# A change to a kernel

A Trainium2 kernel in Tile for eight cores. Each change is traced through the code before it is run; then its result is given, and at the end why.

## The inputs

From the reference program:

~~~python
kernel_name = 'mk_xattn_seq_d1_seqx_r2_8ccbed'
~~~

The reference program's inputs, by name, type and shape, before any split over the cores:

~~~text
x: bfloat16 [32, 512, 512]
ctx_1024: bfloat16 [32, 512, 512]
L0_xattn_q_norm_g: bfloat16 [512]
L0_xattn_q_norm_b: bfloat16 [512]
L0_xattn_kv_norm_g: bfloat16 [512]
L0_xattn_kv_norm_b: bfloat16 [512]
L0_xattn_Wq: bfloat16 [512, 512]
L0_xattn_Wk: bfloat16 [512, 512]
L0_xattn_Wv: bfloat16 [512, 512]
L0_xattn_Wo: bfloat16 [512, 512]
L0_xattn_bo: bfloat16 [512]
~~~

## The kernel

This version passes the check below.

~~~python
from contextlib import ExitStack
import concourse.bass as bass
import concourse.tile as tile
from concourse import mybir
from concourse.libnrt import (
    PhysicalAddress,
    get_dma_mask_from_physical,
    logical_to_physical_core_id,
)
from concourse.masks import make_identity
AF = mybir.ActivationFunctionType
ALU = mybir.AluOpType
ET = mybir.EngineType
BF = mybir.dt.bfloat16
F32 = mybir.dt.float32
NB = 4
EPS = 1e-5
SCALE = 1.0 / (32.0**0.5)
P = "L0_xattn_"
def input_shard_spec():
    return {}
class Timeline:
    LAT = 0.2
    def __init__(self, misc_bufs):
        self.t = dict(PE=0.0, ACT=0.0, DVE=0.0, POOL=0.0)
        self.ready = {}
        self.misc = [0.0] * misc_bufs
        self.mi = 0
        self.s = [0.0] * 3
        self.si = 0
    def run(self, eng, cost, dep=0.0):
        self.t[eng] = max(self.t[eng], dep) + cost
        return self.t[eng]
    def at(self, needs):
        t = 0.0
        for n in needs:
            if n not in self.ready:
                return None
            t = max(t, self.ready[n])
        return t
    def misc_next(self):
        return self.misc[self.mi % len(self.misc)]
    def misc_done(self, t):
        self.misc[self.mi % len(self.misc)] = t
        self.mi += 1
def kernel(tc, ins, outs):
    nc = tc.nc
    x, ctx, out = ins["x"], ins["ctx_1024"], outs[0]
    flat = lambda t: t.flatten().rearrange("(p f) -> p f", p=128)
    by_rank = out.rearrange("(r b) (p n) d -> b p r (n d)", b=NB, n=4)
    recv_d = nc.dram_tensor("recv_d", [3, 7, 128, 2048], BF)
    with (
        tc.sbuf_pool(name="const", bufs=1) as cp,
        tc.sbuf_pool(name="work", bufs=1) as wp,
        tc.psum_pool(name="psum", bufs=1) as pp,
        tc.manual_schedule(engines={ET.PE, ET.Activation, ET.DVE, ET.Pool, ET.SP}),
        ExitStack() as stack,
    ):
        xs = [cp.tile([128, 4, 512], BF, name=f"x{b}") for b in range(NB)]
        W = {n: cp.tile([128, 4, 512], BF, name=n) for n in ("Wq", "Wk", "Wv", "Wo")}
        gb_raw = cp.tile([128, 4, 4], BF, name="gb_raw")
        gb = cp.tile([128, 4, 4], F32, name="gb")
        bo = cp.tile([128, 512], BF, name="bo")
        ident = cp.tile([128, 128], BF, name="ident")
        part = cp.tile([128, 128], BF, name="part")
        zero = cp.tile([128, 512], BF, name="zero")
        neghalf = cp.tile([128, 4], F32, name="neghalf")
        recv = cp.tile([128, 7, 2048], BF, name="recv")
        rs = cp.tile([128, NB, 64], F32, name="rs")
        cs = {}
        pid_s = nc.sync.partition_id() * NB
        def batch(t, b):
            return t[bass.ds(pid_s + b, 1)].rearrange("o p d -> (o p) d")
        def load_tok(dst, src):
            nc.sync.dma_start(out=dst[:].rearrange("p n d -> p (n d)"), in_=flat(src))
        def load_ctx(b):
            cs[b] = wp.tile([128, 4, 512], BF, name="c", tag="c", bufs=2)
        def load_w(n):
            nc.sync.dma_start(
                out=W[n][:], in_=ins[P + n][:, :].rearrange("(d p) h -> p d h", p=128)
            )
        nc.vector.memset(zero[:], 0.0)
        nc.vector.memset(neghalf[:], -0.5)
        nc.vector.memset(part[:], 1.0 / 128)
        x0 = batch(x, 0).rearrange("(p n) d -> p n d", n=4)
        for n in range(4):
            nc.sync.dma_start(out=xs[0][:, n, :], in_=x0[:, n, :])
        load_ctx(0)
        c0 = batch(ctx, 0).rearrange("(p n) d -> p n d", n=4)
        for n in range(4):
            nc.sync.dma_start(out=cs[0][:, n, :], in_=c0[:, n, :])
        warm = wp.tile([128, 1], F32, name="warm", tag="warm", bufs=1)
        nc.scalar.activation(warm[:], neghalf[:, 0:1], AF.Exp)
        make_identity(nc, ident[:])
        for k, n in enumerate(("q_norm_g", "q_norm_b", "kv_norm_g", "kv_norm_b")):
            nc.gpsimd.dma_start(
                out=gb_raw[:, k, :].unsqueeze(2),
                in_=ins[P + n][:].rearrange("(d p) -> p d", p=128).unsqueeze(2),
            )
        load_w("Wq")
        load_w("Wk")
        load_w("Wv")
        load_ctx(1)
        load_tok(cs[1], batch(ctx, 1))
        load_tok(xs[1], batch(x, 1))
        load_w("Wo")
        nc.sync.dma_start(out=bo[:], in_=ins[P + "bo"][:].unsqueeze(0).to_broadcast([128, 512]))
        for b in range(2, NB):
            load_tok(xs[b], batch(x, b))
        cc = stack.enter_context(
            tc.collective(
                replica_groups=[list(range(8))],
                shared_outs=[recv_d[:], recv[:]],
                sems=8,
            )
        )
        tl = Timeline(2)
        LAT = tl.LAT
        def misc(shape, dt=F32):
            return pp.tile(shape, dt, name="misc", tag="misc", bufs=2)
        QT, KT, VA, TT, CTX, CTT, H, PT = {}, {}, {}, {}, {}, {}, {}, {}
        mv, rstd, nmr, ve, neg, xn, stats = {}, {}, {}, {}, {}, {}, {}
        def ln_stats(b, which, n):
            src = xs[b] if which == "x" else cs[b]
            key = (b, which)
            if n == 0:
                mv[key] = wp.tile([128, 4, 2], F32, name="mv", tag="mv", bufs=4)
            st = wp.tile([128, 6], F32, name="st", tag="st", bufs=6)
            nc.vector.bn_stats(st[:], src[:, n, :])
            stats[(b, which, n)] = st
            tl.run("DVE", 0.61)
        def ln_aggr(b, which, n):
            nc.vector.bn_aggr(mv[(b, which)][:, n, :], stats.pop((b, which, n))[:])
            tl.run("DVE", 0.08)
        def ln_rstd(b, which, lo=0, hi=4):
            key = (b, which)
            if lo == 0:
                for d, nm in ((rstd, "rstd"), (nmr, "nmr"), (ve, "ve"), (neg, "neg")):
                    d[key] = wp.tile([128, 4], F32, name=nm, tag=nm, bufs=4)
                xn[key] = wp.tile([128, 4, 512], BF, name="xn", tag="xn" + which, bufs=1)
            R = slice(lo, hi)
            nc.vector.tensor_scalar(ve[key][:, R], mv[key][:, R, 1], EPS, None, op0=ALU.add)
            nc.vector.tensor_scalar(neg[key][:, R], mv[key][:, R, 0], -1.0, None, op0=ALU.mult)
            nc.gpsimd.tensor_tensor(rstd[key][:, R], ve[key][:, R], neghalf[:, R], op=ALU.pow)
            nc.gpsimd.tensor_tensor(nmr[key][:, R], neg[key][:, R], rstd[key][:, R], op=ALU.mult)
        def ln_norm(b, which, n, eng):
            key = (b, which)
            src = xs[b] if which == "x" else cs[b]
            if eng == "ACT":
                nc.scalar.activation(
                    xn[key][:, n, :], src[:, n, :], AF.Identity,
                    scale=rstd[key][:, n : n + 1], bias=nmr[key][:, n : n + 1],
                )
            elif eng == "POOL":
                nc.gpsimd.tensor_scalar(
                    xn[key][:, n, :], src[:, n, :],
                    rstd[key][:, n : n + 1], nmr[key][:, n : n + 1],
                    op0=ALU.mult, op1=ALU.add,
                )
            else:
                nc.vector.tensor_scalar(
                    xn[key][:, n, :], src[:, n, :],
                    mv[key][:, n, 0:1], rstd[key][:, n : n + 1],
                    op0=ALU.subtract, op1=ALU.mult,
                )
        def pe(cost, needs):
            return tl.run("PE", cost, max(tl.at(needs) + LAT, tl.misc_next())) + LAT
        def xt_new(b, which):
            TT[(b, which)] = wp.tile([128, 4, 512], BF, name="T" + which, tag="T" + which, bufs=1)
        def xt_pe(b, which, ps, j, d, n):
            nc.tensor.transpose(
                ps[:, j, n * 128 : n * 128 + 128],
                xn[(b, which)][:, n, d * 128 : d * 128 + 128],
                ident[:],
            )
        def xt_evac(b, which, ps, j, d, act=False):
            k = 0 if which == "x" else 2
            g1, b1 = gb[:, k, d : d + 1], gb[:, k + 1, d : d + 1]
            if act:
                nc.scalar.activation(
                    TT[(b, which)][:, d, :], ps[:, j, :], AF.Identity, bias=b1, scale=g1
                )
            else:
                nc.vector.tensor_scalar(
                    TT[(b, which)][:, d, :], ps[:, j, :], g1, b1, op0=ALU.mult, op1=ALU.add
                )
        def job_xt(b, which, d2, needs):
            if d2 == 0:
                xt_new(b, which)
            t = pe(0.55, needs)
            ps = misc([128, 2, 512], BF)
            for j in range(2):
                for n in range(4):
                    xt_pe(b, which, ps, j, d2 * 2 + j, n)
            for j in range(2):
                xt_evac(b, which, ps, j, d2 * 2 + j)
            t = tl.run("DVE", 0.91, t)
            tl.misc_done(t + LAT)
            tl.ready[("T", b, which, d2)] = t
        def evac(dst, src, act=False):
            if act:
                nc.scalar.copy(dst, src)
            else:
                nc.vector.tensor_copy(dst, src)
        def qk(b, which, m, act=False):
            T, w, D = (TT[(b, "x")], "Wq", QT) if which == "q" else (TT[(b, "c")], "Wk", KT)
            D[(b, m)] = wp.tile([128, 512], BF, name=which + "T", tag=which + "T", bufs=6)
            ps = misc([128, 512])
            for d in range(4):
                nc.tensor.matmul(
                    ps[:], W[w][:, d, m * 128 : m * 128 + 128], T[:, d, :],
                    start=(d == 0), stop=(d == 3),
                )
            evac(D[(b, m)][:], ps[:], act)
        def job_qk(b, which, m, needs):
            t = pe(1.06, needs)
            qk(b, which, m)
            t = tl.run("DVE", 0.6, t)
            tl.misc_done(t + LAT)
            tl.ready[(which, b, m)] = t
        def job_v(b, c, needs):
            t = pe(1.06, needs)
            if c == 0:
                VA[b] = wp.tile([128, 4, 16, 33], BF, name="VA", tag="VA", bufs=2)
                nc.gpsimd.memset(VA[b][:, :, :, 32:33], 1.0)
            ps = misc([128, 512])
            for d in range(4):
                nc.tensor.matmul(
                    ps[:], TT[(b, "c")][:, d, c * 128 : c * 128 + 128], W["Wv"][:, d, :],
                    start=(d == 0), stop=(d == 3),
                )
            evac(VA[b][:, c, :, 0:32], ps[:].rearrange("p (h e) -> p h e", h=16))
            t = tl.run("DVE", 0.6, t)
            tl.misc_done(t + LAT)
            tl.ready[("v", b, c)] = t
        def pt_block(b, m, c, hl, n):
            if b < NB - 1:
                t = PT[2 * (4 * b + m) + c // 2].rearrange("p (c h q) -> p c h q", c=2, h=4)
                return t[:, c % 2, hl, n * 128 : n * 128 + 128]
            t = PT[8 * b + 4 * (m // 2) + n].rearrange("p (g c h q) -> p g c h q", g=2, c=4, h=4)
            return t[:, m % 2, c, hl, :]
        def job_av(b, m, ns, needs, ps=None):
            k = len(ns)
            t = pe(0.41 * k, needs)
            ps = misc([128, k, 4, 33]) if ps is None else ps
            if m == 0 and ns[0] == 0:
                CTX[b] = wp.tile([128, 4, 512], BF, name="ctxo", tag="ctxo", bufs=2)
            for i, n in enumerate(ns):
                for hl in range(4):
                    for c in range(4):
                        nc.tensor.matmul(
                            ps[:, i, hl, :],
                            pt_block(b, m, c, hl, n),
                            VA[b][:, c, m * 4 + hl, :],
                            start=(c == 0), stop=(c == 3),
                        )
            r = rs[:, b, m * 16 + ns[0] * 4 : m * 16 + ns[0] * 4 + 4 * k]
            r = r.rearrange("p (n h) -> p n h", n=k)
            nc.vector.reciprocal(r, ps[:, :, :, 32])
            nc.vector.tensor_tensor(
                CTX[b][:, ns[0] : ns[0] + k, m * 128 : m * 128 + 128].rearrange(
                    "p n (h e) -> p n h e", h=4
                ),
                ps[:, :, :, 0:32],
                r.unsqueeze(3).to_broadcast([128, k, 4, 32]),
                op=ALU.mult,
            )
            t = tl.run("DVE", 0.58 if k == 2 else 0.45, t)
            tl.misc_done(t + LAT)
            for n in ns:
                tl.ready[("av", b, m, n)] = t
        def job_ct(b, ms, ns, needs):
            if ms[0] == 0 and ns[0] == 0:
                CTT[b] = wp.tile([128, 4, 512], BF, name="ctt", tag="ctt", bufs=2)
            k = len(ms) * len(ns)
            t = pe(0.07 * k, needs)
            ps = misc([128, len(ms), len(ns), 128], BF)
            for i, m in enumerate(ms):
                for j, n in enumerate(ns):
                    nc.tensor.transpose(
                        ps[:, i, j, :], CTX[b][:, n, m * 128 : m * 128 + 128], ident[:]
                    )
            evac(
                CTT[b][:, ms[0] : ms[0] + len(ms), ns[0] * 128 : (ns[-1] + 1) * 128],
                ps[:].rearrange("p m n q -> p m (n q)"),
            )
            t = tl.run("DVE", 0.07 + 0.066 * k, t)
            tl.misc_done(t + LAT)
            for m in ms:
                for n in ns:
                    tl.ready[("ct", b, m, n)] = t
        def job_wo(b, n, needs):
            if n == 0:
                H[b] = wp.tile([128, 4, 512], BF, name="h", tag="h", bufs=2)
            t = pe(1.06, needs)
            ps = misc([128, 512])
            for m in range(4):
                nc.tensor.matmul(
                    ps[:], CTT[b][:, m, n * 128 : n * 128 + 128], W["Wo"][:, m, :],
                    start=(m == 0), stop=(m == 3),
                )
            nc.vector.tensor_tensor(H[b][:, n, :], ps[:], bo[:], op=ALU.add)
            t = tl.run("DVE", 0.6, t)
            tl.misc_done(t + LAT)
            tl.ready[("h", b, n)] = t
        def gelu(b, lo, hi, src=None):
            nc.scalar.activation(
                H[b][:, lo:hi, :], H[b][:, lo:hi, :] if src is None else src, AF.Gelu
            )
        def finish(b, lo, hi, eng):
            eng.tensor_tensor(
                xs[b][:, lo:hi, :], H[b][:, lo:hi, :], xs[b][:, lo:hi, :], op=ALU.add
            )
            send(b, lo, hi)
        sent = []
        def send(b, lo=0, hi=4):
            sem = cc.sems[len(sent)]
            L, R = lo * 512, hi * 512
            mine = xs[b][:].rearrange("p n d -> p (n d)")[:, L:R]
            if b < NB - 1:
                slot = lambda r: recv_d[b, r - 1][:, L:R]
                full = recv_d[b][:, :, L:R]
            else:
                slot = lambda r: recv[:, r - 1, L:R]
                full = recv[:, :, L:R]
            for arm in tc.SwitchCoreId([ET.Pool, ET.SP], n=256):
                rank = arm.logical % 8
                if rank == 0:
                    total = 0
                    for r in range(1, 8):
                        ph = logical_to_physical_core_id(arm.logical + r, arm.node_id_4)
                        m = get_dma_mask_from_physical(ph, int(arm) % 128)
                        total += bin(m).count("1")
                    if not sent:
                        cc.wait_entry_barrier(synchronizes=[recv_d[:], recv[:]])
                    nc.sync.dma_start(out=flat(out[b])[:, L:R], in_=mine)
                    cc.wait_inc(sem, total, acquire=[full])
                    if b == NB - 1:
                        nc.sync.dma_start(out=by_rank[b][:, 1:8, L:R], in_=full)
                    else:
                        for r in range(1, 8):
                            nc.sync.dma_start(out=flat(out[4 * r + b])[:, L:R], in_=slot(r))
                else:
                    me = int(arm) % 128
                    tgt = logical_to_physical_core_id(
                        arm.logical - arm.logical % 8, arm.node_id_4
                    )
                    pa = PhysicalAddress.from_phys(tgt, node_id=arm.node_id_4)
                    cc.remote_dma(
                        slot(rank), mine,
                        remote_sem=sem,
                        pid=pa.pnc,
                        routing_id=pa.rid,
                        dma_engine_mask=get_dma_mask_from_physical(me, tgt),
                    )
            sent.append(b)
        S = lambda: pp.tile([128, 2, 512], F32, name="S", tag="S", bufs=3)
        def spin(k, ps=None):
            ps = S() if ps is None else ps
            for i in range(k):
                nc.tensor.matmul(ps[:, 0, :], zero[:, 0:128], zero[:], start=True, stop=True)
        def prologue_xt(which):
            xt_new(0, which)
            pair = [misc([128, 2, 512], BF) for _ in range(2)]
            for n in range(4):
                for d in range(4):
                    xt_pe(0, which, pair[d // 2], d % 2, d, n)
            for d in (0, 2, 1, 3):
                xt_evac(0, which, pair[d // 2], d % 2, d, act=(d < 2))
        spin(22)
        for which in ("x", "c"):
            for n in range(4):
                ln_stats(0, which, n)
                if n > 0:
                    ln_aggr(0, which, n - 1)
                if n == 2:
                    ln_rstd(0, which, 0, 2)
                    if which == "x":
                        ln_norm(0, "x", 0, "ACT")
                        ln_norm(0, "x", 1, "POOL")
            ln_aggr(0, which, 3)
            ln_rstd(0, which, 2, 4)
            if which == "x":
                ln_norm(0, "x", 2, "ACT")
                ln_norm(0, "x", 3, "POOL")
        nc.vector.tensor_copy(gb[:], gb_raw[:])
        prologue_xt("x")
        for n in range(4):
            ln_norm(0, "c", n, "DVE")
        spin(1)
        qk(0, "q", 0, act=True)
        prologue_xt("c")
        qk(0, "q", 1, act=True)
        qk(0, "k", 0, act=True)
        for d2 in range(2):
            for w in "xc":
                tl.ready[("T", 0, w, d2)] = 0.0
        tl.ready[("q", 0, 0)] = tl.ready[("q", 0, 1)] = 0.0
        tl.ready[("k", 0, 0)] = 0.7
        for e in ("ACT", "DVE", "POOL"):
            tl.t[e] = 0.0
        GR = 16 * NB
        RING = 6
        sps = {}
        def place(g):
            b, s = divmod(g, 16)
            if b < NB - 1:
                return b, s // 4, None, (s % 4,)
            return b, s // 8 * 2 + s % 2, s % 8 // 2, (0, 1, 2, 3)
        def score_needs(g):
            b, m, qc, ch = place(g)
            needs = [("k", b, m), ("q", b, m)]
            u = g // 2 - RING
            if g % 2 == 0 and u >= 0:
                if u < 8 * (NB - 1):
                    needs.append(("av", u // 8, u // 2 % 4, 3))
                else:
                    needs.append(("av", NB - 1, u // 4 % 2 * 2 + 1, u % 4))
            return needs
        def scores(g):
            b, m, qc, ch = place(g)
            t = max(tl.t["PE"], tl.at(score_needs(g)) + LAT)
            t0 = max(t + 0.11, tl.s[tl.si % 3])
            t1 = max(t0, tl.s[(tl.si + 1) % 3])
            tl.t["PE"] = t1 + 0.4
            tile2 = [S(), S()]
            step = 512 // len(ch)
            if g > GR - 6:
                spin(2, tile2[0])
            for j, c in enumerate(ch):
                for hl in range(4):
                    q0 = 0 if qc is None else qc * 128
                    nc.tensor.matmul(
                        tile2[hl // 2][:, hl % 2, j * step : j * step + step],
                        KT[(b, m)][hl * 32 : hl * 32 + 32, c * 128 : c * 128 + 128],
                        QT[(b, m)][hl * 32 : hl * 32 + 32, q0 : q0 + step],
                        start=True, stop=True,
                    )
            if g % 2 == 0:
                PT[g // 2] = wp.tile([128, 4096], BF, name="PT", tag="PT", bufs=RING)
            for pr in range(2):
                if qc is None:
                    dst = PT[g // 2].rearrange("p (c h q) -> p c h q", c=2, h=4)[
                        :, g % 2, 2 * pr : 2 * pr + 2, :
                    ]
                    src = tile2[pr][:]
                else:
                    dst = PT[g // 2].rearrange("p (g c h q) -> p g h c q", g=2, c=4, h=4)[
                        :, g % 2, 2 * pr : 2 * pr + 2, :, :
                    ]
                    src = tile2[pr][:].rearrange("p h (c q) -> p h c q", c=4)
                nc.scalar.activation(dst, src, AF.Exp, scale=SCALE)
                t = tl.run("ACT", 0.904, (t0 if pr == 0 else t1) + 0.28 + LAT)
                tl.s[tl.si % 3] = t + LAT
                tl.si += 1
            tl.ready[("p", g)] = tl.t["ACT"]
        jobs = []
        def add(due, cost, needs, fn, *args):
            jobs.append((due, len(jobs), cost, needs, lambda: fn(*args, needs)))
        for b in range(NB):
            g0 = 16 * b
            if b > 0:
                for w, dd in (("c", 9), ("x", 7)):
                    old = [("q" if w == "x" else "k", b - 1, 3)]
                    if w == "c":
                        old.append(("v", b - 1, 3))
                    for d2 in range(2):
                        add(g0 - dd + d2, 0.55, [("n", b, w)] + old, job_xt, b, w, d2)
            for m in range(4):
                for which, w, dd in (("k", "c", 3), ("q", "x", 2.5)):
                    if (b, which, m) in ((0, "k", 0), (0, "q", 0), (0, "q", 1)):
                        continue
                    needs = [("T", b, w, 0), ("T", b, w, 1)]
                    i = 4 * b + m - 6
                    if i >= 0:
                        needs.append(("p", 4 * i + 3))
                    add(g0 + (4 * m if b < NB - 1 else m + m // 2 * 6) - dd, 1.06, needs, job_qk, b, which, m)
            for c in range(4):
                needs = [("T", b, "c", 0), ("T", b, "c", 1)]
                if b >= 2:
                    needs.append(("av", b - 2, 3, 3))
                add(g0 + 2 + c + (b == NB - 1) * 3, 1.06, needs, job_v, b, c)
            vs = [("v", b, c) for c in range(4)]
            if b >= 2:
                vs.append(("ct", b - 2, 3, 3))
            if b < NB - 1:
                for m in range(4):
                    e = g0 + 4 * m + 3
                    for n in (0, 2):
                        add(e + 3 + n // 2, 0.82, vs + [("p", e)], job_av, b, m, (n, n + 1))
                    needs = [("av", b, m, 1), ("av", b, m, 3)]
                    if b >= 2:
                        needs.append(("h", b - 2, 3))
                    add(e + 5, 0.28, needs, job_ct, b, (m,), (0, 1, 2, 3))
            else:
                for n in range(4):
                    for m in range(4):
                        e = g0 + 2 * n + m + m // 2 * 6
                        if (m, n) != (3, 3):
                            add(e + 3, 0.41, vs + [("p", e)], job_av, b, m, (n,))
                    if n < 3:
                        needs = [("av", b, m, n) for m in range(4)] + [("h", b - 2, 3)]
                        add(g0 + 13 + 2 * n, 0.28, needs, job_ct, b, (0, 1, 2, 3), (n,))
            for n in range(4 if b < NB - 1 else 3):
                needs = [("ct", b, m, n) for m in range(4)]
                if b >= 2:
                    needs.append(("sent", b - 2))
                due = g0 + 20 + n if b < NB - 1 else g0 + 14 + 2 * n
                add(due, 1.06, needs, job_wo, b, n)
        def ln_tasks():
            for b in range(1, NB):
                for w in "cx":
                    for n in range(4):
                        if w == "c" and n == 0 and b >= 2:
                            while ("n", b - 2, "c") not in tl.ready and b > 2:
                                yield False
                        ln_stats(b, w, n)
                        if n > 0:
                            ln_aggr(b, w, n - 1)
                        yield True
                    ln_aggr(b, w, 3)
                    if b > 1:
                        while ("T", b - 1, w, 1) not in tl.ready:
                            yield False
                    ln_rstd(b, w)
                    t = tl.run("DVE", 0.15)
                    tl.run("POOL", 1.1, t + LAT)
                    for n in range(4):
                        ln_norm(b, w, n, "POOL")
                    tl.ready[("n", b, w)] = tl.run("POOL", 3.0)
                    if w == "c" and b + 1 < NB:
                        load_ctx(b + 1)
                        load_tok(cs[b + 1], batch(ctx, b + 1))
                    yield True
        ln = ln_tasks()
        gelus = [((0, 0, 4), (1, 0, 4)), ((2, 0, 2), (2, 2, 4)), ((3, 0, 1), (3, 1, 2))]
        late = []
        def run_late(limit):
            while late and late[0][0] + LAT <= limit:
                t, bb, lo, hi = late.pop(0)
                tl.run("DVE", 0.07 + 0.27 * (hi - lo), t + LAT)
                finish(bb, lo, hi, nc.vector)
        g = 0
        while g < GR or jobs:
            run_late(max(tl.t["DVE"], tl.t["PE"]))
            while tl.t["DVE"] <= tl.t["PE"] + 0.7 and next(ln, False):
                pass
            if gelus and g < GR:
                h = tl.at([("h", bb, n) for bb, lo, hi in gelus[0] for n in range(lo, hi)])
                if h is not None and h <= tl.t["ACT"] + 0.5:
                    tl.run("ACT", 1.3, h)
                    for bb, lo, hi in gelus.pop(0):
                        t = tl.run("ACT", 0.05 + 0.43 * (hi - lo))
                        gelu(bb, lo, hi)
                        if bb < 2:
                            t = tl.run("POOL", 1.05 * (hi - lo), t + LAT)
                            tl.ready[("sent", bb)] = t
                            finish(bb, lo, hi, nc.gpsimd)
                        else:
                            late.append((t, bb, lo, hi))
                    tl.run("ACT", 1.3)
            now = tl.t["PE"]
            best = None
            if g < GR:
                t = tl.at(score_needs(g))
                if t is not None:
                    st = max(now, t + LAT, tl.s[tl.si % 3], tl.s[(tl.si + 1) % 3] - 0.3)
                    best = (max(st - now - 0.1, 0.0), g, -1, None)
            for job in jobs:
                t = tl.at(job[3])
                if t is None:
                    continue
                st = max(now, t + LAT, tl.misc_next())
                cand = (max(st - now - 0.1, 0.0), job[0], job[1], job)
                if best is None or cand[:3] < best[:3]:
                    best = cand
            if best is None:
                if next(ln, None) is None:
                    raise RuntimeError("schedule stuck")
                continue
            if best[3] is None:
                scores(g)
                g += 1
            else:
                jobs.remove(best[3])
                best[3][4]()
        b = NB - 1
        run_late(1e9)
        todo = [p for group in gelus for p in group] + [(b, 2, 3)]
        for bb, lo, hi in todo:
            gelu(bb, lo, hi)
        for bb, lo, hi in todo[:-1]:
            finish(bb, lo, hi, nc.vector)
        acc = S()[:, 0, :]
        tl.ready.update({("av", b, 3, 3): 0.0})
        job_ct(b, (0, 1, 2), (3,), [])
        nc.tensor.matmul(acc, part[:], bo[:], start=True, stop=False)
        job_av(b, 3, (3,), [], S()[:, 0, 0:132].rearrange("p (o h e) -> p o h e", o=1, h=4))
        for m in range(3):
            nc.tensor.matmul(
                acc, CTT[b][:, m, 384:512], W["Wo"][:, m, :], start=False, stop=False
            )
        job_ct(b, (3,), (3,), [])
        for bb, lo, hi in todo[-1:]:
            finish(bb, lo, hi, nc.vector)
        nc.tensor.matmul(acc, CTT[b][:, 3, 384:512], W["Wo"][:, 3, :], start=False, stop=True)
        gelu(b, 3, 4, src=acc.unsqueeze(1))
        finish(b, 3, 4, nc.vector)
~~~

## The check

Each version is built for the chip and then run in the instruction-level simulator with its race detector on. The run must end, and the outputs must be finite and agree with the reference within bounds. A version can fail by a data race, a semaphore race, a deadlock, NaN or inf, wrong values, a read of memory that it has not written, or a refusal by the build. The simulator fills memory that was never written with NaN and refuses most reads of bytes that still belong to an earlier tile. Tile gives a tile its slot at its first write; tiles of one tag take their slots in the order in which the code first writes them, while other ready work may be reordered; a deadlock over slots is found when the kernel is built.

## Change 1, to the kernel above

~~~diff
--- before.py
+++ after.py
@@ -44,13 +44,131 @@
         self.misc[self.mi % len(self.misc)] = t
         self.mi += 1
 def kernel(tc, ins, outs):
+    with tc.sbuf_pool(name="const", bufs=1) as cp:
+        main(tc, ins, outs, cp)
+def layer_norm_safe(nc, pool, neghalf, src, dst):
+    mv = pool.tile([128, 4, 2], F32, name="mv", tag="mv", bufs=2)
+    for n in range(4):
+        st = pool.tile([128, 6], F32, name="st", tag="st", bufs=2)
+        nc.vector.bn_stats(st[:], src[:, n, :])
+        nc.vector.bn_aggr(mv[:, n, :], st[:])
+    ve = pool.tile([128, 4], F32, name="ve", tag="ve", bufs=2)
+    rstd = pool.tile([128, 4], F32, name="rstd", tag="rstd", bufs=2)
+    nc.vector.tensor_scalar(ve[:], mv[:, :, 1], EPS, None, op0=ALU.add)
+    nc.gpsimd.tensor_tensor(rstd[:], ve[:], neghalf[:], op=ALU.pow)
+    for n in range(4):
+        nc.vector.tensor_scalar(
+            dst[:, n, :], src[:, n, :], mv[:, n, 0:1], rstd[:, n : n + 1],
+            op0=ALU.subtract, op1=ALU.mult,
+        )
+def safe_path(tc, ins, outs, W, gb, bo, ident, neghalf):
+    nc = tc.nc
+    x, ctx, out = ins["x"], ins["ctx_1024"], outs[0]
+    flat = lambda t: t.flatten().rearrange("(p f) -> p f", p=128)
+    with (
+        tc.sbuf_pool(name="safe", bufs=1) as sp,
+        tc.psum_pool(name="safe_psum", bufs=1) as pp,
+        tc.For_i(0, x.shape[0], 1) as i,
+    ):
+        one = lambda t: flat(t[bass.ds(i, 1)].rearrange("o p d -> (o p) d"))
+        ps = lambda shape, dt=F32: pp.tile(shape, dt, name="ps", tag="ps", bufs=4)
+        T = {}
+        raw = {}
+        for k, (w, t) in enumerate((("x", x), ("c", ctx))):
+            raw[w] = sp.tile([128, 4, 512], BF, name="raw" + w)
+            xn = sp.tile([128, 4, 512], BF, name="xn" + w)
+            T[w] = sp.tile([128, 4, 512], BF, name="T" + w)
+            nc.sync.dma_start(out=raw[w][:].rearrange("p n d -> p (n d)"), in_=one(t))
+            layer_norm_safe(nc, sp, neghalf, raw[w], xn)
+            for d in range(4):
+                tp = ps([128, 512], BF)
+                for n in range(4):
+                    nc.tensor.transpose(
+                        tp[:, n * 128 : n * 128 + 128], xn[:, n, d * 128 : d * 128 + 128], ident[:]
+                    )
+                nc.vector.tensor_scalar(
+                    T[w][:, d, :], tp[:], gb[:, 2 * k, d : d + 1], gb[:, 2 * k + 1, d : d + 1],
+                    op0=ALU.mult, op1=ALU.add,
+                )
+        QT = sp.tile([128, 4, 512], BF, name="QT")
+        KT = sp.tile([128, 4, 512], BF, name="KT")
+        V = sp.tile([128, 4, 512], BF, name="V")
+        for m in range(4):
+            for dst, w, t in ((QT, "Wq", "x"), (KT, "Wk", "c")):
+                acc = ps([128, 512])
+                for d in range(4):
+                    nc.tensor.matmul(
+                        acc[:], W[w][:, d, m * 128 : m * 128 + 128], T[t][:, d, :],
+                        start=(d == 0), stop=(d == 3),
+                    )
+                nc.vector.tensor_copy(dst[:, m, :], acc[:])
+            acc = ps([128, 512])
+            for d in range(4):
+                nc.tensor.matmul(
+                    acc[:], T["c"][:, d, m * 128 : m * 128 + 128], W["Wv"][:, d, :],
+                    start=(d == 0), stop=(d == 3),
+                )
+            nc.vector.tensor_copy(V[:, m, :], acc[:])
+        CTX = sp.tile([128, 4, 512], BF, name="CTX")
+        for h in range(16):
+            m, rows = h // 4, slice(h % 4 * 32, h % 4 * 32 + 32)
+            for n in range(4):
+                sc = ps([128, 512])
+                nc.tensor.matmul(
+                    sc[:], QT[rows, m, n * 128 : n * 128 + 128], KT[rows, m, :],
+                    start=True, stop=True,
+                )
+                mx = sp.tile([128, 1], F32, name="mx", tag="mx", bufs=2)
+                sm = sp.tile([128, 1], F32, name="sm", tag="sm", bufs=2)
+                p = sp.tile([128, 512], BF, name="p", tag="p", bufs=2)
+                pt = sp.tile([128, 4, 128], BF, name="pt", tag="pt", bufs=2)
+                nc.vector.tensor_reduce(mx[:], sc[:], axis=mybir.AxisListType.X, op=ALU.max)
+                nc.vector.tensor_scalar(mx[:], mx[:], -SCALE, None, op0=ALU.mult)
+                nc.scalar.activation(
+                    p[:], sc[:], AF.Exp, bias=mx[:, 0:1], scale=SCALE, accum_out=sm[:, 0:1]
+                )
+                tp = ps([128, 4, 128], BF)
+                for c in range(4):
+                    nc.tensor.transpose(tp[:, c, :], p[:, c * 128 : c * 128 + 128], ident[:])
+                nc.vector.tensor_copy(pt[:], tp[:])
+                o = ps([128, 32])
+                for c in range(4):
+                    nc.tensor.matmul(
+                        o[:], pt[:, c, :], V[:, c, h * 32 : h * 32 + 32],
+                        start=(c == 0), stop=(c == 3),
+                    )
+                nc.vector.reciprocal(sm[:], sm[:])
+                nc.vector.tensor_scalar(
+                    CTX[:, n, h * 32 : h * 32 + 32], o[:], sm[:, 0:1], None, op0=ALU.mult
+                )
+        CTT = sp.tile([128, 4, 512], BF, name="CTT")
+        for m in range(4):
+            tp = ps([128, 512], BF)
+            for n in range(4):
+                nc.tensor.transpose(
+                    tp[:, n * 128 : n * 128 + 128], CTX[:, n, m * 128 : m * 128 + 128], ident[:]
+                )
+            nc.vector.tensor_copy(CTT[:, m, :], tp[:])
+        H = sp.tile([128, 4, 512], BF, name="H")
+        for n in range(4):
+            acc = ps([128, 512])
+            for m in range(4):
+                nc.tensor.matmul(
+                    acc[:], CTT[:, m, n * 128 : n * 128 + 128], W["Wo"][:, m, :],
+                    start=(m == 0), stop=(m == 3),
+                )
+            nc.vector.tensor_tensor(H[:, n, :], acc[:], bo[:], op=ALU.add)
+        nc.scalar.activation(H[:], H[:], AF.Gelu)
+        Y = sp.tile([128, 4, 512], BF, name="Y")
+        nc.vector.tensor_tensor(Y[:], H[:], raw["x"][:], op=ALU.add)
+        nc.sync.dma_start(out=one(out), in_=Y[:].rearrange("p n d -> p (n d)"))
+def main(tc, ins, outs, cp):
     nc = tc.nc
     x, ctx, out = ins["x"], ins["ctx_1024"], outs[0]
     flat = lambda t: t.flatten().rearrange("(p f) -> p f", p=128)
     by_rank = out.rearrange("(r b) (p n) d -> b p r (n d)", b=NB, n=4)
     recv_d = nc.dram_tensor("recv_d", [3, 7, 128, 2048], BF)
     with (
-        tc.sbuf_pool(name="const", bufs=1) as cp,
         tc.sbuf_pool(name="work", bufs=1) as wp,
         tc.psum_pool(name="psum", bufs=1) as pp,
         tc.manual_schedule(engines={ET.PE, ET.Activation, ET.DVE, ET.Pool, ET.SP}),
@@ -67,6 +185,10 @@
         neghalf = cp.tile([128, 4], F32, name="neghalf")
         recv = cp.tile([128, 7, 2048], BF, name="recv")
         rs = cp.tile([128, NB, 64], F32, name="rs")
+        flags = cp.tile([128, 8], F32, name="flags")
+        mine_bad = cp.tile([128, 1], F32, name="mine_bad")
+        total_bad = cp.tile([1, 1], mybir.dt.int32, name="total_bad")
+        ones = cp.tile([128, 1], F32, name="ones")
         cs = {}
         pid_s = nc.sync.partition_id() * NB
         def batch(t, b):
@@ -81,6 +203,8 @@
             )
         nc.vector.memset(zero[:], 0.0)
         nc.vector.memset(neghalf[:], -0.5)
+        nc.vector.memset(flags[:], 0.0)
+        nc.vector.memset(ones[:], 1.0)
         nc.vector.memset(part[:], 1.0 / 128)
         x0 = batch(x, 0).rearrange("(p n) d -> p n d", n=4)
         for n in range(4):
@@ -110,8 +234,8 @@
         cc = stack.enter_context(
             tc.collective(
                 replica_groups=[list(range(8))],
-                shared_outs=[recv_d[:], recv[:]],
-                sems=8,
+                shared_outs=[recv_d[:], recv[:], flags[:]],
+                sems=9,
             )
         )
         tl = Timeline(2)
@@ -314,7 +438,6 @@
             send(b, lo, hi)
         sent = []
         def send(b, lo=0, hi=4):
-            sem = cc.sems[len(sent)]
             L, R = lo * 512, hi * 512
             mine = xs[b][:].rearrange("p n d -> p (n d)")[:, L:R]
             if b < NB - 1:
@@ -323,6 +446,17 @@
             else:
                 slot = lambda r: recv[:, r - 1, L:R]
                 full = recv[:, :, L:R]
+            def store():
+                nc.sync.dma_start(out=flat(out[b])[:, L:R], in_=mine)
+            def collect():
+                if b == NB - 1:
+                    nc.sync.dma_start(out=by_rank[b][:, 1:8, L:R], in_=full)
+                else:
+                    for r in range(1, 8):
+                        nc.sync.dma_start(out=flat(out[4 * r + b])[:, L:R], in_=slot(r))
+            to_rank0(slot, mine, full, store, collect)
+        def to_rank0(slot, mine, full, before=lambda: None, after=lambda: None):
+            sem = cc.sems[len(sent)]
             for arm in tc.SwitchCoreId([ET.Pool, ET.SP], n=256):
                 rank = arm.logical % 8
                 if rank == 0:
@@ -332,14 +466,10 @@
                         m = get_dma_mask_from_physical(ph, int(arm) % 128)
                         total += bin(m).count("1")
                     if not sent:
-                        cc.wait_entry_barrier(synchronizes=[recv_d[:], recv[:]])
-                    nc.sync.dma_start(out=flat(out[b])[:, L:R], in_=mine)
+                        cc.wait_entry_barrier(synchronizes=[recv_d[:], recv[:], flags[:]])
+                    before()
                     cc.wait_inc(sem, total, acquire=[full])
-                    if b == NB - 1:
-                        nc.sync.dma_start(out=by_rank[b][:, 1:8, L:R], in_=full)
-                    else:
-                        for r in range(1, 8):
-                            nc.sync.dma_start(out=flat(out[4 * r + b])[:, L:R], in_=slot(r))
+                    after()
                 else:
                     me = int(arm) % 128
                     tgt = logical_to_physical_core_id(
@@ -353,7 +483,7 @@
                         routing_id=pa.rid,
                         dma_engine_mask=get_dma_mask_from_physical(me, tgt),
                     )
-            sent.append(b)
+            sent.append(full)
         S = lambda: pp.tile([128, 2, 512], F32, name="S", tag="S", bufs=3)
         def spin(k, ps=None):
             ps = S() if ps is None else ps
@@ -606,3 +736,21 @@
         nc.tensor.matmul(acc, CTT[b][:, 3, 384:512], W["Wo"][:, 3, :], start=False, stop=True)
         gelu(b, 3, 4, src=acc.unsqueeze(1))
         finish(b, 3, 4, nc.vector)
+        inv = rs[:].rearrange("p b k -> p (b k)")
+        lo_hi = wp.tile([128, 2], F32, name="lo_hi", tag="lo_hi", bufs=1)
+        nc.vector.tensor_reduce(lo_hi[:, 0:1], inv, axis=mybir.AxisListType.X, op=ALU.min)
+        nc.vector.tensor_reduce(lo_hi[:, 1:2], inv, axis=mybir.AxisListType.X, op=ALU.max)
+        nc.vector.tensor_scalar(mine_bad[:], lo_hi[:, 0:1], 1e-30, None, op0=ALU.is_lt)
+        nc.vector.tensor_scalar(
+            mine_bad[:], lo_hi[:, 1:2], 1e30, mine_bad[:, 0:1], op0=ALU.is_gt, op1=ALU.add
+        )
+        to_rank0(lambda r: flags[:, r - 1 : r], mine_bad[:], flags[:])
+        count = S()[0:1, 0, 0:16]
+        nc.tensor.matmul(count[:, 0:8], ones[:], flags[:], start=True, stop=True)
+        nc.tensor.matmul(count[:, 8:9], ones[:], mine_bad[:], start=True, stop=True)
+        nc.vector.tensor_reduce(
+            total_bad[:], count[:, 0:9], axis=mybir.AxisListType.X, op=ALU.add
+        )
+    bad = nc.values_load(total_bad[0:1, 0:1], min_val=0, max_val=1024)
+    with tc.If(bad > 0):
+        safe_path(tc, ins, outs, W, gb, bo, ident, neghalf)
~~~

### Trace

1. Hunks in order.
 - `kernel` now opens the `const` pool and calls `main(tc, ins, outs, cp)`. `layer_norm_safe` and `safe_path` are new, with pools `safe` (SBUF) and `safe_psum` (tag `ps`, bufs=4).
 - `main` drops its own `const` pool line.
 - New const tiles: `flags` [128,8] F32, `mine_bad` [128,1] F32, `total_bad` [1,1] int32, `ones` [128,1] F32.
 - DVE memsets of `flags` and `ones`.
 - Collective: `flags[:]` joins `shared_outs`, sems 8 to 9.
 - `send` is split into `store`, `collect` and `to_rank0`; `sent` now holds APs.
 - Tail: min/max of `rs`, `mine_bad`, a ninth send, two fp32 matmuls into an `S` tile, a reduce to int32, `values_load`, and `tc.If(bad > 0)` around `safe_path`.

2. Pool lifetime. `total_bad`, `W`, `gb`, `bo`, `ident` and `neghalf` are used after the inner `with` ends. They come from `cp`, which closes only in `kernel`, after `main` returns. `work` and `psum` close before `safe_path` opens its own pools. PSUM in the main part is S 3 x 2 banks plus misc 2 = 8; in the safe part it is 4. New const bytes are tens per partition. The safe tiles are thirteen of 4 KiB and some smaller ones, in space that `work` (over 100 KiB) gave back. No space fault.

3. Does the refactor of `send` keep the order on rank 0? Before: barrier on first use, store, `wait_inc`, collect. After: `if not sent: cc.wait_entry_barrier(...)`, `before()`, `cc.wait_inc(sem, total, acquire=[full])`, `after()`. The closures capture `b, L, R, mine, full, slot` of the same call and run at once, so no late binding occurs. `after()` runs inside the arm loop, as the old lines did. Same sequence.

4. Semaphore count. Sends: (0,0,4), (1,0,4), (2,0,2), (2,2,4), (3,0,1), (3,1,2), then (3,2,3), then (3,3,4): eight, indices 0 to 7. `sem = cc.sems[len(sent)]` is read before `sent.append(full)`, so the first call takes 0 and the eighth 7. The flag send takes `cc.sems[8]`, the ninth of `sems=9`. Each semaphore serves one send with one wait for `total`, so no other send's increments can meet the wait. `sent` is tested only for emptiness and length, so holding APs is harmless.

5. Who writes `flags` before it is read? DVE memsets all eight columns. On rank 0, peers r=1..7 write columns 0..6; column 7 stays 0.0. On other ranks all eight columns stay 0.0. No unwritten byte.
 Can a peer's write meet the memset? The memset precedes `tc.collective`, and `flags[:]` is in both `shared_outs` and `synchronizes`, so the entry handshake names it. The handshake's internals are not printed. The eight earlier sends also precede this one on every sender, and rank 0's waits come after the barrier. Nothing in the printed lines leaves the memset outside it.

6. Is the PE read of `flags` ordered after the arrivals? Earlier received bytes were read by SP inside the arm; now PE reads outside it. The wait is `cc.wait_inc(sem, total, acquire=[full])` with `full = flags[:]`. That declares an access of `flags`, and the later `matmul(count[:, 0:8], ones[:], flags[:])` uses the same tile, from which Tile derives a dependency. The read and the acquire cover the same eight columns. This is the newest pattern in the change; the declared acquire closes it.

7. The narrow transfer: 4 bytes per partition into adjacent columns. The Trainium skill's page on DMA says transfers below 512 B are read-modify-write, in its line-rate entry. Could two peers lose each other's column? The values are all 0.0 if no row is bad, over a 0.0 memset, so even a lost write would leave the same value. The byte ranges named are disjoint, so no overlap of accesses is declared. Closed for this run's values.

8. Is every entry of `rs` written before the min and max? Width is 64 per batch: `m * 16 + ns[0] * 4` with length 4k. For b<3: m 0..3, ns (0,1) and (2,3) give 0..7 and 8..15 of each 16. For b=3 the single n give 0..3, 4..7, 8..11, 12..15; (3,3) comes from the tail `job_av(b, 3, (3,), ...)`, before the reduces. 4 x 64 = 256 columns, all written. Both producer and reader are DVE; Tile orders the tile accesses.

9. Values. `rs` holds 1/sum of 512 exponentials. The passing output implies finite ordinary sums, so `lo < 1e-30` and `hi > 1e30` are both 0.0. `mine_bad` is written by the first `tensor_scalar`, then read as pointer scalar and rewritten by the second: (hi > 1e30) + mine_bad = 0. One immediate and one pointer scalar in one instruction; the page on DVE scalar operands says an immediate is fp32 whatever the dtype of the other scalar, so the mix is described. The [128,1] in-place output has one element per partition, so no element precedes its own scalar read.

10. The count matmuls. `count = S()[0:1, 0, 0:16]` is one bank. lhsT `ones` is [128,1], rhs [128,8] then [128,1], both F32; output columns 0..7 and 8. The second `start=True` clears bits in that bank. The PSUM page says that only bits are cleared and data stays; the first group is already stopped, so nothing accumulates on it. The reduce reads columns 0..8, all written. The S slot: `acc`, the `job_av` tile and `count` are three allocations over three slots, each consumed by already issued work. No cycle.

11. The reduce `total_bad` is int32 with `op=ALU.add` from an fp32 PSUM view on VectorE. VectorE may read PSUM, and a 4-byte SBUF output is legal. Would the builder's low-precision accumulation check object to int32? Its rule is not printed. The output is 32 bits wide, yet it is not fp32. This stays an open build risk rather than a shown fault. The min and max reduces write F32.

12. `values_load(total_bad[0:1, 0:1], min_val=0, max_val=1024)`. The value is 0, in range. 9 x 128 = 1152 would exceed it, but only with nearly all rows bad. `bad > 0` is false on every core, so `safe_path` does not execute; it must still build.

13. Build of `safe_path`. Each `ps` tile is filled by PE and read by DVE or ACT before four more are needed; at most `sc`, `tp`, `o` are live within one trip. Transposes write BF from BF. `QT[rows, ...]` and `KT[rows, ...]` start on the same partition, 0/32/64/96. `o` is [128,32] from `pt[:, c, :]` and a 32-column slice of `V`. `mx`, `sm`, `p`, `pt` with bufs=2 are consumed in the same trip. GpSimd touches only `ve`, `neghalf`, `rstd` in SBUF. `one(out)` is [128,2048], as is `Y` flattened. No slot cycle or illegal operand is found.

14. Weighing. Ordering, semaphore indices, shapes and written bytes all close, and the fallback is not taken. The riskiest new access is the PE read of `flags` after remote writes, closed by `cc.wait_inc(sem, total, acquire=[full])`. The remaining doubt is a builder check on the int32 add reduce or on building the conditional path. The forecast is that the version passes.

Verdict before the run: it passes the check (chance of passing: 69 in 100).

### Result

The version was refused by the build.

~~~text
ValueError: Not accumulating in float32! This might be a precision bug. Fix or silence `with nc.allow_low_precision(reason=...):`
~~~

## Trying a fix

Step 11 left this open: the message "Not accumulating in float32!" fits the `op=ALU.add` reduce of `count[:, 0:9]` into the int32 `total_bad`. A repair can sum into F32 and convert afterwards; the other printed reduces and `accum_out` already write F32.

~~~diff
--- before.py
+++ after.py
@@ -749,7 +749,9 @@
         nc.tensor.matmul(count[:, 0:8], ones[:], flags[:], start=True, stop=True)
         nc.tensor.matmul(count[:, 8:9], ones[:], mine_bad[:], start=True, stop=True)
+        bad_sum = wp.tile([1, 1], F32, name="bad_sum", tag="bad_sum", bufs=1)
         nc.vector.tensor_reduce(
-            total_bad[:], count[:, 0:9], axis=mybir.AxisListType.X, op=ALU.add
+            bad_sum[:], count[:, 0:9], axis=mybir.AxisListType.X, op=ALU.add
         )
+        nc.vector.tensor_copy(total_bad[:], bad_sum[:])
     bad = nc.values_load(total_bad[0:1, 0:1], min_val=0, max_val=1024)
     with tc.If(bad > 0):
~~~

The sum now accumulates in F32, and the copy to int32 is exact because the count is an integer of at most 1152. The new tile has its own tag and a few bytes. What the refusal hid remains: the narrow remote writes into `flags`, the PE read after them, `values_load`, and the build of `safe_path` under `tc.If`. The trace found no fault in these, so a pass is more likely than not. Chance of passing: 69 in 100.

The patched version passed the check.

The run confirms that the F32 sum and the copy get past the refusal and that `safe_path` builds; the patched version was not run on a chip. With a count of 0 it does not test `safe_path`'s values. The patch cures the fault and gives up no overlap or part of the change; it adds one tile and one copy. The forecast's "at most 1152" is wrong: two tests per row allow 8 x 128 x 2 = 2048, still exact in F32.

## Why change 1 failed

The rule is the build's own: a `tensor_reduce` with `op=ALU.add` needs a float32 destination, and the 32-bit width of int32 does not meet it. It holds whatever the values are, so small whole counts do not exempt a reduce. By its message, the refusal can be silenced on purpose with `nc.allow_low_precision(reason=...)`; this version does not do that. Before the change the kernel had no `tensor_reduce` at all, and its matmul sums went into F32 PSUM tiles, so nothing met the rule.

On a chip. The build refuses this version, so no program exists and nothing reaches a chip.

The trace in hindsight. Step 11 went wrong in its weighing. It quoted the right line, asked whether the low-precision check would object, and then left "an open build risk rather than a shown fault" because "Its rule is not printed". A refusal by the build counts as a failure, and the code shows a contrast: every other reduce, into `lo_hi` and `mx`, writes F32. Step 14 then put the PE read of `flags` above this line, which every build meets.

Step 6 treats `cc.wait_inc` as a wait; it only declares the gain, and the later read of the `acquire=` buffer waits. The conclusion stands. Step 7 closes on equal values; the patched version keeps that transfer and passed. Step 10 counts three `S` allocations over three slots, but leaves out the score tiles before them; the slot order holds anyway, as the patched version shows. Step 12 miscounts its bound: column 7 of `flags` stays 0.0 and `mine_bad` adds two tests, so the count can reach 2048, and it can pass 1024 when little more than half of the rows fail both tests; in this run it is 0.

To carry over. When a change adds a `tensor_reduce` with `op=ALU.add`, check that its output tile is float32; an int32 destination is refused although it is 32 bits wide, unless the code silences the check with `nc.allow_low_precision(reason=...)`. The safe form sums in F32 and converts with a copy.
